# A change to a kernel

A Trainium2 kernel in raw Bass. Each change is traced through the code before it is run; then its result is given, and at the end why.

## The inputs

The reference program's inputs, by name, type and shape:

~~~text
x: float32 [4, 256, 64, 64]
L0_conv_qkv_w: float32 [768, 256, 1, 1]
L0_conv_qkv_g: float32 [768]
L0_conv_qkv_b: float32 [768]
L0_conv_qkv_m: float32 [768]
L0_conv_qkv_v: float32 [768]
L0_conv_proj_w: float32 [256, 256, 1, 1]
L0_conv_proj_g: float32 [256]
L0_conv_proj_b: float32 [256]
L0_conv_proj_m: float32 [256]
L0_conv_proj_v: float32 [256]
L0_conv_pe_w: float32 [256, 1, 7, 7]
L0_conv_pe_g: float32 [256]
L0_conv_pe_b: float32 [256]
L0_conv_pe_m: float32 [256]
L0_conv_pe_v: float32 [256]
L1_conv_w_off: float32 [27, 256, 3, 3]
L1_conv_b_off: float32 [27]
L1_conv_w_dcn: float32 [256, 256, 3, 3]
L1_conv_b_dcn: float32 [256]
~~~

## The kernel

This version passes the check below. Parts that the changes do not touch are left out, as marked.

~~~python
import numpy as np
import concourse.bass as bass
from concourse import mybir
from contextlib import ExitStack
F32 = mybir.dt.float32
F16 = mybir.dt.float16
I32 = mybir.dt.int32
ALU = mybir.AluOpType
ACT = mybir.ActivationFunctionType
AX = mybir.AxisListType
B, C, H, W = 4, 256, 64, 64
P = 128
KC = C // P
AREA = 4
NA = B * AREA
AN = H * W // AREA
HEADS, HD = 8, C // 8
HG, HQ = 2, 4
NT = AN // P
CH = AN // 512
# ... lines 21 to 26 left out
GH, GW = H + 3, W + 4
REC = 2 * C
TCH = 8
# ... lines 30 to 33 left out
QB, KB, PEB, PJB = 0, 2, 4, 6
class Chain:
    def __init__(self, eng, sem, base=0):
        self.eng, self.sem, self.base, self.n = eng, sem, base, 0
# ... lines 38 to 41 left out
    def wait(self, n=None):
        self.eng.wait_ge(self.sem, self.base + (self.n if n is None else n))
# ... lines 44 to 46 left out
def build(nc, xa, consts, bn, vbn, wq, wv, wp, toe, woff, boff, basep, wd, bd, out):
    top = ExitStack()
    with top:
# ... lines 50 to 53 left out
        def sem(name):
            return top.enter_context(nc.semaphore(name))
        s_gate = sem("s_pool_gate")
        ya_d = nc.dram_tensor("attn_out", (NA, P, KC, AN), F32).ap()
        v_d = nc.dram_tensor("v_pixel_major", (HG, NA, P, NT, P), F32).ap()
# ... lines 59 to 65 left out
        gn = sb(top, "gn", [P, NA, 4])
# ... lines 67 to 92 left out
        with ExitStack() as st:
# ... lines 94 to 103 left out
            with nc.Block() as block:
                @block.sync
                def _(sp):
# ... lines 107 to 114 left out
                def _(dve):
# ... lines 116 to 119 left out
                    dve.sem_inc(s_used, 2)
                    dve.wait_ge(s_cst, 32)
                    dve.tensor_scalar(bns[:, 3, :], bns[:, 3, :], BN_EPS, None, ALU.add).then_inc(s_bv, 1)
# ... lines 123 to 130 left out
                    first = ch.n
                    STEPS = AREA * KC * CH + KC
                    with dve.Fori(0, B) as b:
                        lp = Chain(dve, s_ch, b * STEPS + first)
                        for a in range(AREA):
# ... lines 136 to 140 left out
                            dve.sem_inc(s_used, 1)
# ... lines 142 to 151 left out
                def _(act):
# ... lines 153 to 155 left out
                    act.activation(rst[:, :, :], rst[:, :, :], ACT.Sqrt, bias=epst[:, :]).then_inc(s_std, 1)
                @block.tensor
                def _(pe):
# ... lines 159 to 162 left out
        with ExitStack() as st:
            wqk = sb(st, "wqk", [P, KC, 4, P])
            wvs = sb(st, "wvs", [P, KC, C])
            vsh = sb(st, "vsh", [P, C])
            ones = sb(st, "ones", [P, HD])
            xin = sb(st, "xin", [P, KC, AN])
            cur = sb(st, "cur", [P, 4])
            xn = sb(st, "xn", [P, KC, AN])
# ... lines 171 to 173 left out
            qs2 = sb(st, "qs", [98, 2, HG, HQ, AN], F16)
            ks2 = sb(st, "ks", [98, 2, HG, HQ, AN], F16)
            vt = sb(st, "vt", [P, HG, NT, P])
            nmx = sb(st, "nmx", [P, HG, HQ * NT, CH])
            nm = sb(st, "nm", [P, HG, HQ * NT])
            mhi = sb(st, "mhi", [HQ * NT, HG, P], F16)
            mlo = sb(st, "mlo", [HQ * NT, HG, P], F16)
            pr = sb(st, "pr", [P, NT, HQ, 512])
            psum = sb(st, "psum", [P, 2, HQ, 512])
            num = sb(st, "num", [P, CH, 512])
            vsc = num[:, 0, 0:C]
            dnm = sb(st, "dnm", [P, CH, 512])
            yo = sb(st, "yo", [P, CH, 512])
            vrow = yo[:, :, :].rearrange("p c (v n) -> p (c v) n", n=C)
            ering = [pb(st, f"ering{n}", [P, 512]) for n in range(2)]
            mring = [pb(st, f"mring{n}", [P, 512]) for n in range(3)]
            wbank = pb(st, "wbank", [P, 512])
            acc = pb(st, "acc", [P, 512])
            den = pb(st, "den", [P, 512])
            s_w = sem("s_w")
            s_ready, s_ksz = sem("s_setup_done"), sem("s_shift_rows")
            s_xin, s_cur, s_xn = sem("s_xin"), sem("s_cur"), sem("s_xn")
            s_qk, s_qke = sem("s_qk"), sem("s_qk_evac")
            s_v = sem("s_v")
            s_hl = sem("s_hilo")
            s_stk = [sem("s_stacked0"), sem("s_stacked1")]
            s_mm = sem("s_max_scores")
            s_mf = sem("s_max_taken")
            s_ve = sem("s_v_evac")
            s_nm, s_mt, s_ms = sem("s_nm"), sem("s_max_transposed"), sem("s_max_split")
            s_mrow = [sem("s_maxrow0"), sem("s_maxrow1")]
            s_s, s_e, s_pv = sem("s_scores"), sem("s_exp"), sem("s_pv")
# ... lines 206 to 232 stand in the diff
                return j * (HG * MXN) + (g * MXN + n)
            def qcount(j, g, n):
                return j * (HG * 2 * QKN) + (g * 2 * QKN + 2 * n)
            def share(slot, first, last, n):
                if not first <= slot < last:
                    return range(0)
                k = last - first
                return range(n * (slot - first) // k, n * (slot - first + 1) // k)
            def stack_rows(eng, j, odd, g, heads):
                for dst, r, src, t in ((qs2, 0, qkh, 0), (ks2, 0, qkh, 1), (qs2, 2, qkh, 0), (ks2, 1, qkh, 1),
                                       (qs2, 1, qkl, 0), (ks2, 2, qkl, 1)):
                    if src is qkl:
                        eng.wait_ge(s_hl, j * 4 + (2 * g + t + 1))
                    for h in heads:
                        eng.dma_start(dst[HD * r:HD * r + HD, odd, g, h, :], src[HD * h:HD * h + HD, t, :]
                                      ).then_inc(s_stk[g], 16)
            def over_areas(eng, body, NA=NA):
# ... lines 250 to 254 left out
            with nc.Block() as block:
                @block.sync
                def _(sp):
                    sp.dma_start(wqk[:, :, :, :], wq).then_inc(s_w, 16)
                    sp.dma_start(wvs[:, :, :], wv).then_inc(s_w, 16)
                    sp.dma_start(vrow, vbn.unsqueeze(0).broadcast_to([P, 4, C])).then_inc(s_w, 16)
                    def load_x(j):
                        src = xa[j:j + 1] if isinstance(j, int) else xa[bass.ds(j, 1)]
                        sp.dma_start(xin[:, :, :], src.rearrange("a p k n -> p (a k) n")).then_inc(s_xin, 16)
                    def stack(j, odd, g, heads=range(HQ)):
                        sp.wait_ge(s_qke, qcount(j, g, QKN))
                        stack_rows(sp, j, odd, g, heads)
                    def max_rows(j, odd, g):
                        sp.wait_ge(s_ms, j * (2 * HG) + (2 * g + 2))
                        for r, src in ((96, mhi), (97, mlo)):
                            sp.dma_start(qs2[r:r + 1, odd, g, :, :].rearrange("o h n -> o (h n)"),
                                         src[:, g, :]).then_inc(s_mrow[g], 16)
                    def store(dst, j, src, done):
                        to = dst[j:j + 1] if isinstance(j, int) else dst[bass.ds(j, 1)]
                        sp.dma_start(to.rearrange("a p t c -> p (a t) c"), src).then_inc(done, 16)
                    def store_out(i, g, c):
                        sp.wait_ge(s_yo, i * (HG * CH) + (g * CH + c + 1))
                        to = ya_d[i:i + 1] if isinstance(i, int) else ya_d[bass.ds(i, 1)]
                        sp.dma_start(to[:, :, g, c * 512:(c + 1) * 512].rearrange("a p n -> p (a n)"), yo[:, c, :]
# ... lines 279 to 287 stand in the diff
                            store_out(i - 1, 1, 1)
                        if not last:
                            stack(i + 1, 1 - odd, 0)
# ... lines 291 to 293 left out
                        if not last:
# ... lines 295 to 298 left out
                    for g in range(HG):
                        stack(0, 0, g, range(HQ // 2))
                    max_rows(0, 0, 0)
                    over_areas(sp, body)
                    store_out(NA - 1, 1, 1)
                    for c in range(CH):
                        sp.wait_ge(s_out[c], 16 * NA * HG)
                    sp.wait_ge(s_vout, 16 * HG * NA)
# ... lines 307 to 339 stand in the diff
                            gp.wait_ge(s_stk[0], j * STK + STK)
                        elif not isinstance(j, int) or j:
                            gp.wait_ge(s_stk[1], j * STK)
                        gp.sem_inc(s_gate, 1)
                        gp.tensor_tensor(qkl[:, t, :], qkf[:, t, :], qkh[:, t, :], ALU.subtract).then_inc(s_hl, 1)
                    def divide(i, g, c):
                        n = g * CH + c
                        gp.wait_ge(s_fin, i * (HG * CH) + (n + 1))
                        gp.wait_ge(s_rc, i * (HG * CH * RP) + (n + 1) * RP)
                        if g or not isinstance(i, int) or i:
                            gp.wait_ge(s_out[c], i * (16 * HG) + g * 16)
                        gp.sem_inc(s_gate, 1)
                        gp.tensor_tensor(yo[:, c, :], num[:, c, :], dnm[:, c, :], ALU.mult).then_inc(s_yo, 1)
# ... lines 353 to 375 stand in the diff
                    over_areas(gp, body)
                    divide(NA - 1, 1, 1)
                @block.scalar
                def _(act):
# ... lines 380 to 385 stand in the diff
                            act.wait_ge(s_qk, j * (2 * QKN) + (g * QKN + n + 1))
                            if n == 0 and (g or not isinstance(j, int) or j):
                                act.wait_ge(s_hl, j * 4 + 2 * g)
                                act.wait_ge(s_stk[1 - g], j * STK + g * STK)
                        col = (QB, KB)[t] + g
                        act.activation((qkf, qkh)[part][:, t, c * 512:(c + 1) * 512], wbank[:, :],
                                       ACT.Identity, bias=bsh[:, col:col + 1], scale=bsc[:, col:col + 1]
                                       ).then_inc(s_qke, 1)
                    def copy_num(i, g, c):
                        n = g * CH + c
                        act.wait_ge(s_pv, i * (HG * STEPS) + (g * STEPS + (c + 1) * NT + 1))
                        if n >= 2 or not isinstance(i, int) or i:
                            act.wait_ge(s_yo, i * (HG * CH) + (n - 1))
# ... lines 399 to 417 stand in the diff
                                    n = slot * 2 + x
# ... lines 419 to 426 stand in the diff
                                    copy_den(i, g, 0)
                                if not (first and g == 0):
                                    if slot == NUM_SLOT[1]:
# ... lines 430 to 437 stand in the diff
                                qk_evac(0, g, n, part)
                        act.wait_ge(s_qke, qcount(0, g, QKN))
                        stack_rows(act, 0, 0, g, range(HQ // 2, HQ))
                    over_areas(act, body)
                    copy_num(NA - 1, 1, 1)
                    copy_den(NA - 1, 1, 1)
                @block.vector
                def _(dve):
                    ch = Chain(dve, s_dv)
                    dve.wait_ge(s_w, 48)
                    dve.tensor_scalar(vrow[:, 3, :], vrow[:, 3, :], BN_EPS, None, ALU.add).then_inc(s_vs, 1)
                    dve.wait_ge(s_vs, 2)
                    ch.step(dve.reciprocal(vsh[:, :], vsc))
                    ch.step(dve.tensor_tensor(vsc, vrow[:, 0, :], vsh[:, :], ALU.mult))
                    ch.step(dve.tensor_tensor(vrow[:, 2, :], vrow[:, 2, :], vsc, ALU.mult))
                    ch.did(dve.tensor_tensor(vsh[:, :], vrow[:, 1, :], vrow[:, 2, :], ALU.subtract))
# ... lines 454 to 456 left out
                    dve.sem_inc(s_ready, 1)
# ... lines 458 to 464 left out
                    def max_parts(j, g):
                        dve.wait_ge(s_mt, j * HG + (g + 1))
                        dve.wait_ge(s_mrow[g], j * 32)
                        dve.tensor_scalar(mhi[:, g, :], wbank[0:HQ * NT, 0:P], 1.0 / MS, None,
                                          ALU.mult).then_inc(s_ms, 1)
                        dve.wait_ge(s_ms, j * (2 * HG) + (2 * g + 1))
                        dve.scalar_tensor_tensor(mlo[:, g, :], wbank[0:HQ * NT, 0:P], 1.0 / MS, mhi[:, g, :],
                                                 ALU.mult, ALU.subtract).then_inc(s_ms, 1)
                    def recip(i, g, c, part):
                        dve.wait_ge(s_dn, i * (HG * CH) + (g * CH + c + 1))
                        cols = slice(part * 512 // RP, (part + 1) * 512 // RP)
                        dve.reciprocal(dnm[:, c, cols], dnm[:, c, cols]).then_inc(s_rc, 1)
                    def body(i, odd, first, last):
                        for g in range(HG):
                            before = (i, 0, 1) if g else (i - 1, 1, 1)
                            for slot in range(SLOTS):
                                if not (g and last):
                                    mx = share(slot, 0, M_END, MXN)
                                    for n in mx[:1]:
# ... lines 484 to 505 stand in the diff
                                if 0 < slot - DEN_SLOT[1] <= RP and not (first and g == 0):
                                    recip(*before, slot - DEN_SLOT[1] - 1)
                    for n in range(MXN):
# ... lines 509 to 512 left out
                    for part in range(RP):
                        recip(NA - 1, 1, 1, part)
                @block.tensor
                def _(pe):
                    pe.wait_ge(s_w, 48)
# ... lines 518 to 543 stand in the diff
                        if n == 0:
                            pe.wait_ge(s_stk[g], j * STK + STK)
                        if n >= 3:
                            pe.wait_ge(s_mf, mcount(j, g, n - 2))
                        elif n == 0 and (g or not isinstance(j, int) or j):
                            pe.wait_ge(s_mf, mcount(j, g, 0))
                        pe.matmul(mring[n % 3][:, :], qs2[0:96, odd, g, h, t * P:(t + 1) * P],
                                  ks2[0:96, odd, g, h, c * 512:(c + 1) * 512], start=True, stop=True).then_inc(s_mm, 1)
# ... lines 552 to 558 stand in the diff
                            pe.wait_ge(s_qke, qcount(j, 1, QKN))
                        pe.transpose(wbank[0:HQ * NT, 0:P], nm[:, g, :], ident).then_inc(s_mt, 1)
                    def scores(i, odd, g, n):
                        c, m, h = n // (NT * HQ), n // HQ % NT, n % HQ
                        if n == 0:
                            pe.wait_ge(s_mrow[g], i * 32 + 32)
                        pe.wait_ge(s_e, i * (HG * EXN) + (E0 + g * EXN + n - 1))
                        pe.matmul(ering[n % 2][:, :], ks2[:, odd, g, h, m * P:(m + 1) * P],
                                  qs2[:, odd, g, h, c * 512:(c + 1) * 512], start=True, stop=True).then_inc(s_s, 1)
                    def weigh(i, g, step):
# ... lines 569 to 575 stand in the diff
                            mm = pe.matmul(acc[HD * h:HD * h + HD, :], vt[:, g, m, HD * h:HD * h + HD],
# ... lines 577 to 589 stand in the diff
                            before = (i, 0) if g else (i - 1, 1)
                            for slot in range(SLOTS):
                                units = list(() if g and last else share(slot, 0, M_END, MXN))
                                def pair(x):
                                    scores(i, odd, g, slot * 2 + x)
# ... lines 595 to 620 stand in the diff
                    for n in range(MXN):
                        max_unit(0, 0, 0, n)
                        if n >= MXN // 2 and n % 4 == 0 and n // 4 - MXN // 8 < QKN:
                            qk_tile(0, 1, n // 4 - MXN // 8)
                    max_transpose(0, 0, False)
# ... lines 626 to 633 stand in the diff
        keep = ExitStack()
        top.enter_context(keep)
        va = sb(keep, "va", [P, KC, B, PAIRS, P])
        with ExitStack() as st:
# ... lines 638 to 645 left out
            QUADS = 2 * TCH // 4
            TURNS = C // (2 * TCH)
# ... lines 648 to 650 left out
            with nc.Block() as block:
                @block.sync
                def _(sp):
                    def load_v(half, a):
                        src = v_d[half, a:a + 1] if isinstance(a, int) else v_d[half, bass.ds(a, 1)]
                        rows = slice(a * NT, a * NT + NT) if isinstance(a, int) else bass.ds(a * NT, NT)
                        sp.dma_start(va[:, half, :, :, :].rearrange("p b q c -> p (b q) c")[:, rows, :],
                                     src.rearrange("a p t c -> p (a t) c")).then_inc(s_va[half], 16)
                    def block_of(i, n):
                        sp.wait_ge(s_tp, i * QUADS + (n + 1) * QUADS // 2)
                        src = (toe[:, (i * 2 + n) * TCH:(i * 2 + n + 1) * TCH, :] if isinstance(i, int) else
                               toe[:, bass.ds(i * (2 * TCH) + n * TCH, TCH), :])
                        sp.dma_start(tb[n][:, :, :, :].rearrange("p c e w -> p c (e w)"), src).then_inc(s_t[n], 16)
# ... lines 664 to 698 left out
                def _(pe):
                    pe.sem_inc(s_tp, QUADS)
                    pe.wait_ge(s_vkz, 4)
                    with pe.Fori(0, TURNS) as i:
                        for q in range(QUADS):
                            if q % (QUADS // 2) == 0:
                                pe.wait_ge(s_t[q // (QUADS // 2)], i * 16 + 16)
                                pe.wait_ge(s_vc, i * 2 + q // (QUADS // 2) + 1)
                                for r in range(2):
                                    pe.wait_ge(s_vk[r], i * 2 + q // (QUADS // 2) + 1)
                            pe.wait_ge(s_te, i * QUADS + q + 1)
                            for c4 in range(4):
# ... lines 711 to 719 left out
                                mm = pe.matmul(
# ... lines 721 to 724 left out
                            mm.then_inc(s_tp, 1)
                @block.gpsimd
                def _(gp):
                    gp.memset(zero[:, :], 0.0).then_inc(s_z0, 1)
                    for half in range(2):
                        gp.wait_ge(s_va[half], 16 * NA)
                        gp.sem_inc(s_gate, 1)
                        with gp.Fori(half * TURNS // 2, (half + 1) * TURNS // 2) as i:
                            for n in range(2):
                                gp.wait_ge(s_tp, i * QUADS + (n + 1) * QUADS // 2)
                                gp.sem_inc(s_gate, 1)
# ... lines 736 to 738 left out
                def skew(eng, copy, r, i, half, n):
                    eng.wait_ge(s_tp, i * QUADS + (n + 1) * QUADS // 2)
                    rows = slice(W * r, W * r + W)
                    to, fr = (slice(0, PAIRS - 2), slice(2, PAIRS)) if r == 0 else (slice(2, PAIRS), slice(0, PAIRS - 2))
                    at = i * (2 * TCH) + (n * TCH - half * P)
                    cs = slice(at, at + TCH) if isinstance(i, int) else bass.ds(at, TCH)
                    copy(vk[rows, n, :, :, to].rearrange("p c b q -> p b q c"), va[rows, half, :, fr, cs]).then_inc(s_vk[r], 1)
                def evac(eng, copy, odd, i, half, after):
                    for n in range(2):
                        q = 2 * n + odd
                        eng.wait_ge(s_tp, i * QUADS + (QUADS + q + 1))
                        eng.wait_ge(s_te, i * QUADS + (q + 4))
                        at = i * (2 * TCH) + (q * 4 - half * P)
# ... lines 752 to 756 left out
                def turns(eng, copy, odd):
                    eng.wait_ge(s_va[0], 16 * NA)
                    for n in range(2):
                        skew(eng, copy, odd, 0, 0, n)
                    for half in range(2):
                        last = (half + 1) * TURNS // 2 - 1
                        with eng.Fori(half * TURNS // 2, last) as i:
                            evac(eng, copy, odd, i, half, half)
                        if half == 0:
                            eng.wait_ge(s_va[1], 16 * NA)
                        evac(eng, copy, odd, last, half, 1 if half == 0 else None)
                @block.vector
                def _(dve):
                    dve.sem_inc(s_te, 4)
# ... lines 771 to 775 left out
                def _(act):
                    turns(act, act.copy, 1)
        with ExitStack() as st:
# ... lines 779 to 796 left out
            with nc.Block() as block:
                @block.sync
                def _(sp):
# ... lines 800 to 802 left out
                    def slot(j):
                        return x1[:, :, j * AN:(j + 1) * AN] if isinstance(j, int) else x1[:, :, bass.ds(j * AN, AN)]
                    def load_x(j, odd):
                        sp.wait_ge(s_pin, j + 1)
                        sp.dma_start(slot(j), area(xa, j)).then_inc(s_xr[odd], 16)
                    def step(i, odd, first, last, more=True):
# ... lines 809 to 814 left out
                        sp.dma_start(area(x1_d, i), slot(i)).then_inc(s_x1o, 16)
# ... lines 816 to 825 left out
                    sp.wait_ge(s_x1o, 16 * NA)
                @block.gpsimd
                def _(gp):
                    vtile = va[:, :, :, :, :].rearrange("p k b q c -> p k (b q) c")
                    with gp.Fori(0, NA) as i:
                        gp.wait_ge(s_tr, i * NTL)
                        gp.sem_inc(s_gate, 1)
# ... lines 833 to 836 left out
                def _(pe):
                    pe.wait_ge(s_w, 16)
                    def turn(j):
                        pe.wait_ge(s_pin, j + 1)
                        for n in range(NTL):
# ... lines 842 to 844 left out
                            for t in range(4):
                                mm = pe.transpose(ptr[n][:, t * P:(t + 1) * P],
                                                  pin[:, k, c * 4 + t, :], ident)
                            mm.then_inc(s_tr, 1)
                    def step(i, odd, first, last):
                        if not last:
                            turn(i + 1)
                        for n in range(NTL):
                            c, o = n // KC, n % KC
                            pe.wait_ge(s_y, i * NTL + (CH + c + 1))
                            if not first:
                                pe.wait_ge(s_pje, i * NTL + (n + 1 - NTL))
                            for k in range(KC):
                                mm = pe.matmul(ppj[n][:, :], wpj[:, k, o, :],
                                               pes[:, odd, k, c * 512:(c + 1) * 512], start=k == 0, stop=k == KC - 1)
                            mm.then_inc(s_pj, 1)
# ... lines 861 to 866 left out
                def _(act):
                    def conv(j, odd):
                        for n in range(NTL):
# ... lines 870 to 873 left out
                            act.activation(pes[:, odd, k, c * 512:(c + 1) * 512], ptr[n][:, :], ACT.Identity,
                                           bias=bsh[:, PEB + k:PEB + k + 1], scale=bsc[:, PEB + k:PEB + k + 1]
                                           ).then_inc(s_pes, 1)
                    def step(i, odd, first, last):
                        if not last:
                            conv(i + 1, 1 - odd)
                        for n in range(NTL):
# ... lines 881 to 884 left out
                            act.activation(pj[:, o, c * 512:(c + 1) * 512], ppj[n][:, :], ACT.Identity,
                                           bias=bsh[:, PJB + o:PJB + o + 1], scale=bsc[:, PJB + o:PJB + o + 1]
# ... lines 887 to 890 left out
                    act.activation(rst[:, :, :], rst[:, :, :], ACT.Sqrt, bias=epst[:, :]).then_inc(s_std, 1)
                @block.vector
                def _(dve):
                    def add_attention(j, odd):
                        dve.wait_ge(s_ya[odd], j * 8 + (16 - 8 * odd))
                        for n in range(NTL):
                            k, c = n // CH, n % CH
                            sl = slice(c * 512, (c + 1) * 512)
# ... lines 899 to 901 left out
                    def step(i, odd, first, last):
# ... lines 903 to 909 left out
                        for n in range(NTL):
                            c, o = n // KC, n % KC
                            sl = slice(c * 512, (c + 1) * 512)
                            dve.wait_ge(s_pje, i * NTL + (n + 1))
                            dve.tensor_tensor(tile(n), pj[:, o, sl], tile(n), ALU.add).then_inc(s_x1, 1)
# ... lines 915 to 927 left out
                    dve.wait_ge(s_ch, NA)
# ... lines 929 to 935 left out
        with ExitStack() as st:
# ... lines 937 to 965 left out
            def normalise(eng, b, a, k):
                eng(image(b, k)[:, a * AN:(a + 1) * AN], gn[:, b * AREA, 2 * k:2 * k + 1],
                    gn[:, b * AREA, 2 * k + 1:2 * k + 2]).then_inc(s_n[k], 1)
            ZEROED = 2
            with nc.Block() as block:
                @block.sync
                def _(sp):
# ... lines 973 to 975 left out
                    for b in range(B):
                        for a in range(AREA):
                            sp.wait_ge(s_px, (b * AREA + a + 1) * (NT // 2))
                            for r in range(2):
                                for up in range(2):
                                    first = ((16 * a + r + 1 + up) * GW + 2) * REC + (0 if up else C)
# ... lines 982 to 984 left out
                    for a in range(2):
                        sp.wait_ge(s_tab[a], 16 * 4 * NA // 2)
                @block.gpsimd
                def _(gp):
# ... lines 989 to 996 left out
                def _(pe):
                    pe.wait_ge(s_c, 48)
                    pe.wait_ge(s_z, ZEROED)
                    def turn(b, a):
                        for k in range(KC):
                            pe.wait_ge(s_n[k], b * AREA + a + 1)
                        for h in range(NT // 2):
                            if a or b:
                                pe.wait_ge(s_px, (b * AREA + a - 1) * (NT // 2) + h + 1)
                            for t in range(2):
                                p0 = a * AN + (2 * h + t) * P
                                for k in range(KC):
                                    mm = pe.transpose(pt[h][:, t, k * P:(k + 1) * P], image(b, k)[:, p0:p0 + P], ident)
                            mm.then_inc(s_pt, 1)
                    for a in range(AREA):
                        turn(0, a)
                    for b in range(B):
                        for a in range(AREA):
# ... lines 1015 to 1020 left out
                            for tap in taps:
                                dy, dx = tap // 3 - 1, tap % 3 - 1
                                x0, x1n = max(0, -dx), W - max(0, dx)
                                for j in range(4):
                                    y = 8 * (4 * g + j)
                                    y0, y1 = max(0, -dy - y), min(8, H - dy - y)
                                    mm = pe.matmul(po[g][32 * j:32 * j + 32, :].rearrange(
# ... lines 1028 to 1032 left out
                            if k == KC - 1:
                                mm.then_inc(s_om, 1)
                        for g in range(2):
# ... lines 1036 to 1038 left out
                            for t in range(4):
                                mm = pe.transpose(px[g][:, t, :], om[:, g, t * P:(t + 1) * P], ident)
                            mm.then_inc(s_omt, 1)
                @block.scalar
                def _(act):
# ... lines 1044 to 1046 left out
                    def area(b, a):
# ... lines 1048 to 1050 left out
                        for h in range(NT // 2):
                            act.wait_ge(s_pt, (b * AREA + a) * (NT // 2) + h + 1)
                            act.copy(pix[:, a % 2, 2 * h:2 * h + 2, :], pt[h][:, :, :]).then_inc(s_px, 1)
# ... lines 1054 to 1071 left out
                def _(dve):
# ... lines 1073 to 1112 left out
        with ExitStack() as st:
# ... lines 1114 to 1136 left out
            with nc.Block() as block:
                @block.sync
                def _(sp):
# ... lines 1140 to 1336 left out
~~~

## The check

Each version is built for the chip and then run in the instruction-level simulator with its race detector on. The run must end, and the outputs must be finite and agree with the reference within bounds. A version can fail by a data race, a semaphore race, a deadlock, NaN or inf, wrong values, a read of memory that it has not written, or a refusal by the build. The simulator fills memory that was never written with NaN and refuses most reads of bytes that still belong to an earlier tile. The race detector takes semaphore waits and drains, with what follows from them, as order. Queue order serves between TensorE's matmuls and transposes, except in the row-tile case below; on another engine it does not order a compute instruction's write after an earlier compute instruction's read, whatever the distance. It also counts as data races, when nothing orders them, two engines on one PSUM bank and 32-partition quadrant, reads included; two matmuls from different row tiles of one tiling mode into one bank and quadrant; and two Pool instructions in which different Q7 cores both read or both write the same 16 partitions, the cores being counted from each operand's start partition. A wait on an engine's compute instruction covers its earlier compute instructions. Most reads of SBUF or PSUM bytes last written under another tensor's name are refused, padding included.

## Change 1, to the kernel above

~~~diff
--- before.py
+++ after.py
@@ -206,27 +206,31 @@
             s_fin, s_yo = sem("s_acc_copied"), sem("s_yo")
             s_out, s_vout = [sem("s_att_out0"), sem("s_att_out1")], sem("s_v_out")
             s_pn, s_dv = sem("s_pool_norm"), sem("s_dve_chain2")
-            s_pa, s_p3 = sem("s_pair_added"), sem("s_third_added")
+            s_add = sem("s_added")
             s_den, s_dn, s_rc = sem("s_den"), sem("s_den_copied"), sem("s_recip")
             s_vs = sem("s_vstd")
             QKN = 2 * CH
+            NXN = CH * KC
             MXN = HQ * NT * CH
             EXN = NT * HQ * CH
-            V_AT = (1, NT + 1)
-            QK_TILES = tuple(range(NT + 2, NT + 9, 2))
-            QK_SLOTS = tuple(n + 1 for n in QK_TILES)
-            M_END = NT * HQ - 4
+            NV = NT // 2
+            V_SLOT = (2, 4, 6, 8)
+            QK_SLOT = ((10, 12, 14, 16), (2, 6, 10, 14))
+            NORM_SLOT = (9, 9, 10, 10)
+            M_END = NT * HQ - 6
+            T_SLOT = M_END + 2
             SLOTS = NT * HQ
             STEPS = NT * CH
-            SUMS = STEPS // 2
-            QUADS = SUMS // 2
-            CQ = QUADS // CH
-            DEN_AT = 14
-            NUM_SLOT = (SLOTS // CH + 1, 1)
-            DEN_SLOT = (DEN_AT + 8 * (CQ - 1) + 1, DEN_AT + 8 * (QUADS - 1) + 1 - SLOTS)
+            SUMS = ((0, 4), (4, 4), (8, 4), (12, 4))
+            NS = len(SUMS)
+            ADDS = sum(n - 1 for _, n in SUMS)
+            ADDED = [sum(n - 1 for _, n in SUMS[:k + 1]) for k in range(NS)]
+            ADD_OF = [ADDED[k] - (n - 1) + max(m, 1) for k, (_, n) in enumerate(SUMS) for m in range(n)]
+            CHUNK_SUMS = (2, NS)
+            DEN_AT = (13, 21, 29, SLOTS + 5)
+            NUM_SLOT = (18, 2)
+            DEN_SLOT = (22, 6)
             RP = 4
-            Y_SUM = (2, 0)
-            QL_SUM = 1
             STK = 16 * 6 * HQ
             E0 = 1024
             def mcount(j, g, n):
@@ -279,9 +283,9 @@
                                      ).then_inc(s_out[c], 16)
                     def body(i, odd, first, last):
                         if not last:
-                            sp.wait_ge(s_xn, i + 1)
+                            sp.wait_ge(s_xn, (i + 1) * NXN)
                             load_x(i + 1)
-                        sp.wait_ge(s_ve, i * NT + NT)
+                        sp.wait_ge(s_ve, i * NV + NV)
                         for g in range(HG):
                             store(v_d[g], i, vt[:, g, :, :], s_vout)
                         if not first:
@@ -307,33 +311,20 @@
                 @block.gpsimd
                 def _(gp):
                     gp.memset(ones[:, :], 1.0).then_inc(s_ready, 1)
-                    def normalise(j):
-                        src = gn[:, j:j + 1, :] if isinstance(j, int) else gn[:, bass.ds(j, 1), :]
-                        gp.tensor_copy(cur[:, :], src.rearrange("p a s -> p (a s)")).then_inc(s_cur, 1)
-                        gp.wait_ge(s_cur, j + 1)
-                        gp.wait_ge(s_xin, j * 16 + 16)
+                    gp.wait_ge(s_ready, 1)
+                    def add(i, g, k, x):
+                        first, n = SUMS[k]
+                        q, done = g * NS + k, g * ADDS + ADDED[k] - (n - 1) + x
+                        total = psum[:, q % 2, :, :].rearrange("p h n -> p (h n)")
+                        part = [pr[:, (first + y) % NT, :, :].rearrange("p h n -> p (h n)") for y in range(n)]
+                        gp.wait_ge(s_e, i * (HG * EXN) + (E0 + g * EXN + (first + x + 1) * HQ))
+                        if x == 1:
+                            if q >= 2 or not isinstance(i, int) or i:
+                                gp.wait_ge(s_den, i * (HG * NS) + (q - 1))
+                        else:
+                            gp.wait_ge(s_add, i * (HG * ADDS) + (done - 1))
                         gp.sem_inc(s_gate, 1)
-                        for k in range(KC):
-                            gp.tensor_scalar(xn[:, k, :], xin[:, k, :], cur[:, 2 * k:2 * k + 1],
-                                             cur[:, 2 * k + 1:2 * k + 2], ALU.mult, ALU.add).then_inc(s_pn, 1)
-                        gp.wait_ge(s_pn, j * KC + KC)
-                        gp.sem_inc(s_xn, 1)
-                    def add_quad(i, g, k):
-                        total = psum[:, k % 2, :, :].rearrange("p h n -> p (h n)")
-                        part = [pr[:, (4 * k + x) % NT, :, :].rearrange("p h n -> p (h n)") for x in range(4)]
-                        gp.wait_ge(s_e, i * (HG * EXN) + (E0 + g * EXN + (4 * k + 2) * HQ))
-                        if k >= 2 or g or not isinstance(i, int) or i:
-                            gp.wait_ge(s_den, i * (HG * QUADS) + (g * QUADS + k - 1))
-                        gp.sem_inc(s_gate, 1)
-                        gp.tensor_tensor(total, part[0], part[1], ALU.add).then_inc(s_pa, 1)
-                        gp.wait_ge(s_e, i * (HG * EXN) + (E0 + g * EXN + (4 * k + 3) * HQ))
-                        gp.wait_ge(s_pa, i * (HG * SUMS) + (g * SUMS + 2 * k + 1))
-                        gp.sem_inc(s_gate, 1)
-                        gp.tensor_tensor(total, total, part[2], ALU.add).then_inc(s_p3, 1)
-                        gp.wait_ge(s_e, i * (HG * EXN) + (E0 + g * EXN + (4 * k + 4) * HQ))
-                        gp.wait_ge(s_p3, i * (HG * QUADS) + (g * QUADS + k + 1))
-                        gp.sem_inc(s_gate, 1)
-                        gp.tensor_tensor(total, total, part[3], ALU.add).then_inc(s_pa, 1)
+                        gp.tensor_tensor(total, part[0] if x == 1 else total, part[x], ALU.add).then_inc(s_add, 1)
                     def split(j, g, t):
                         gp.wait_ge(s_qke, qcount(j, g, (t + 1) * CH))
                         if g:
@@ -353,23 +344,23 @@
                     def body(i, odd, first, last):
                         for g in range(HG):
                             before = (i, 0, 1) if g else (i - 1, 1, 1)
-                            for k in range(QUADS):
-                                add_quad(i, g, k)
-                                if k == 0 and g == 0 and not last:
-                                    gp.wait_ge(s_v, i * NT + NT)
-                                    gp.sem_inc(s_gate, 1)
-                                    normalise(i + 1)
-                                if k == Y_SUM[1] and not (first and g == 0):
-                                    divide(*before)
-                                if k == Y_SUM[0]:
-                                    divide(i, g, 0)
-                                if not last and k == QL_SUM:
-                                    for t in range(2):
-                                        split(i + 1, g, t)
-                    normalise(0)
+                            for x in range(1, 4):
+                                add(i, g, 0, x)
+                            if not (first and g == 0):
+                                divide(*before)
+                            for x in range(1, 4):
+                                add(i, g, 1, x)
+                            if not last:
+                                split(i + 1, g, 0)
+                            add(i, g, 2, 1)
+                            if not last:
+                                split(i + 1, g, 1)
+                            for x in range(2, 4):
+                                add(i, g, 2, x)
+                            divide(i, g, 0)
+                            for x in range(1, 4):
+                                add(i, g, 3, x)
                     gp.memset(ks2[96:98, :, :, :, :], MS).then_inc(s_ksz, 1)
-                    gp.wait_ge(s_ksz, 1)
-                    gp.sem_inc(s_gate, 1)
                     for g in range(HG):
                         for t in range(2):
                             split(0, g, t)
@@ -380,6 +371,21 @@
                     act.sem_inc(s_e, E0)
                     act.wait_ge(s_vs, 1)
                     act.activation(vsc, vrow[:, 3, :], ACT.Sqrt).then_inc(s_vs, 1)
+                    def scales(j):
+                        src = gn[:, j:j + 1, :] if isinstance(j, int) else gn[:, bass.ds(j, 1), :]
+                        if not isinstance(j, int) or j:
+                            act.wait_ge(s_xn, j * NXN)
+                        act.copy(cur[:, :], src.rearrange("p a s -> p (a s)")).then_inc(s_cur, 1)
+                    def normalise(j, n):
+                        c, k = n // KC, n % KC
+                        if n == 0:
+                            act.wait_ge(s_cur, j + 1)
+                            act.wait_ge(s_xin, j * 16 + 16)
+                            if not isinstance(j, int) or j:
+                                act.wait_ge(s_v, j * NV)
+                        sl = slice(c * 512, (c + 1) * 512)
+                        act.activation(xn[:, k, sl], xin[:, k, sl], ACT.Identity, bias=cur[:, 2 * k + 1:2 * k + 2],
+                                       scale=cur[:, 2 * k:2 * k + 1]).then_inc(s_xn, 1)
                     def qk_evac(j, g, n, part):
                         t, c = n // CH, n % CH
                         if part == 0:
@@ -399,19 +405,20 @@
                         act.copy(num[:, c, :], acc[:, :]).then_inc(s_fin, 1)
                     def copy_den(i, g, c):
                         n = g * CH + c
-                        act.wait_ge(s_den, i * (HG * QUADS) + (g * QUADS + (c + 1) * CQ))
+                        act.wait_ge(s_den, i * (HG * NS) + (g * NS + CHUNK_SUMS[c]))
                         if n >= 2 or not isinstance(i, int) or i:
                             act.wait_ge(s_yo, i * (HG * CH) + (n - 1))
                         act.copy(dnm[:, c, :], den[:, :]).then_inc(s_dn, 1)
                     def weights_free(i, g, step):
                         act.wait_ge(s_pv, i * (HG * STEPS) + (g * STEPS + step - NT + 2))
-                        if step % 2 == 0:
-                            act.wait_ge(s_pa, i * (HG * SUMS) + (g * SUMS + (step - NT) // 2 + 1))
+                        old = step - NT if step >= NT else step + NT
+                        act.wait_ge(s_add, i * (HG * ADDS) + (g * ADDS + ADD_OF[old] - (0 if step >= NT else ADDS)))
                     def body(i, odd, first, last):
                         for g in range(HG):
                             before = (i, 0, 1) if g else (i - 1, 1, 1)
                             for slot in range(SLOTS):
                                 step = slot // 2
+                                tile = QK_SLOT[g].index(slot - 1) if slot - 1 in QK_SLOT[g] and not last else None
                                 if slot % 2 == 0 and not (first and g == 0 and step < NT):
                                     weights_free(i, g, step)
                                 for x in range(2):
@@ -419,8 +426,8 @@
                                     act.wait_ge(s_s, i * (HG * EXN) + (g * EXN + n + 1))
                                     act.activation(pr[:, step % NT, n % HQ, :], ering[n % 2][:, :],
                                                    ACT.Exp).then_inc(s_e, 1)
-                                    if x == 0 and not last and slot in QK_SLOTS:
-                                        qk_evac(i + 1, g, QK_SLOTS.index(slot), 0)
+                                    if x == 0 and tile is not None:
+                                        qk_evac(i + 1, g, tile, 0)
                                 if slot == NUM_SLOT[0]:
                                     copy_num(i, g, 0)
                                 if slot == DEN_SLOT[0]:
@@ -430,8 +437,17 @@
                                         copy_num(*before)
                                     if slot == DEN_SLOT[1]:
                                         copy_den(*before)
-                                if not last and slot in QK_SLOTS:
-                                    qk_evac(i + 1, g, QK_SLOTS.index(slot), 1)
+                                if tile is not None:
+                                    qk_evac(i + 1, g, tile, 1)
+                                if g == 0 and not last:
+                                    if slot == 0:
+                                        scales(i + 1)
+                                    for n in range(NXN):
+                                        if slot == NORM_SLOT[n]:
+                                            normalise(i + 1, n)
+                    scales(0)
+                    for n in range(NXN):
+                        normalise(0, n)
                     for g in range(HG):
                         for n in range(QKN):
                             for part in range(2):
@@ -484,22 +500,24 @@
                                         max_chunk(i + g, 1 - g, n)
                                 else:
                                     mx = ()
-                                if g == 0:
-                                    if slot == V_AT[0]:
+                                if g == 0 and slot in V_SLOT:
+                                    t = V_SLOT.index(slot)
+                                    if t == 0:
                                         dve.wait_ge(s_vout, i * 32)
-                                    for t in share(slot, *V_AT, NT):
-                                        dve.wait_ge(s_v, i * NT + (t + 1))
-                                        if not first:
-                                            dve.wait_ge(s_pv, i * (HG * STEPS) + (t + 2 - NT))
-                                        dve.tensor_tensor(vt[:, :, t, :], wbank[:, 0:C].rearrange("p (g c) -> p g c", g=HG),
-                                                          vsh[:, :].rearrange("p (g c) -> p g c", g=HG), ALU.add
-                                                          ).then_inc(s_ve, 1)
+                                    dve.wait_ge(s_v, i * NV + (t + 1))
+                                    if not first:
+                                        dve.wait_ge(s_pv, i * (HG * STEPS) + (2 * t - 5))
+                                    dve.tensor_tensor(
+                                        vt[:, :, 2 * t:2 * t + 2, :],
+                                        wbank[:, :].rearrange("p (t g c) -> p g t c", t=2, g=HG),
+                                        vsh[:, :].rearrange("p (g c) -> p g c", g=HG).unsqueeze(2).broadcast_to(
+                                            [P, HG, 2, P]), ALU.add).then_inc(s_ve, 1)
                                 if not (g and last):
                                     for n in mx[1:]:
                                         max_chunk(i + g, 1 - g, n)
                                     if slot == M_END - 1:
                                         max_all(i + g, 1 - g)
-                                    if slot == M_END + 1:
+                                    if slot == T_SLOT + 1:
                                         max_parts(i + g, 1 - g)
                                 if 0 < slot - DEN_SLOT[0] <= RP:
                                     recip(i, g, 0, slot - DEN_SLOT[0] - 1)
@@ -518,26 +536,28 @@
                     pe.sem_inc(s_pv, 1)
                     def qk_tile(j, g, n):
                         t, c = n // CH, n % CH
-                        if g == 0 and n == 0:
-                            pe.wait_ge(s_xn, j + 1)
+                        if g == 0 and t == 0:
+                            pe.wait_ge(s_xn, j * NXN + (c + 1) * KC)
                         if n or (g and isinstance(j, int) and j == 0):
                             pe.wait_ge(s_qke, qcount(j, g, n))
                         elif g:
                             pe.wait_ge(s_ms, j * (2 * HG))
                         elif not isinstance(j, int) or j:
-                            pe.wait_ge(s_ve, j * NT)
+                            pe.wait_ge(s_ve, j * NV)
                         for k in range(KC):
                             mm = pe.matmul(wbank[:, :], wqk[:, k, 2 * g + t, :],
                                            xn[:, k, c * 512:(c + 1) * 512], start=k == 0, stop=k == KC - 1)
                         mm.then_inc(s_qk, 1)
-                    def v_tile(i, t):
+                    def v_pair(i, t):
                         if t:
-                            pe.wait_ge(s_ve, i * NT + t)
+                            pe.wait_ge(s_ve, i * NV + t)
                         else:
                             pe.wait_ge(s_ms, i * (2 * HG) + 2)
-                        for k in range(KC):
-                            mm = pe.matmul(wbank[:, 0:C], xn[:, k, t * P:(t + 1) * P], wvs[:, k, :],
-                                           start=k == 0, stop=k == KC - 1)
+                        for u in range(2):
+                            at = (2 * t + u) * P
+                            for k in range(KC):
+                                mm = pe.matmul(wbank[:, u * C:(u + 1) * C], xn[:, k, at:at + P], wvs[:, k, :],
+                                               start=k == 0, stop=k == KC - 1)
                         mm.then_inc(s_v, 1)
                     def max_unit(j, odd, g, n):
                         h, t, c = n // (NT * CH), n // CH % NT, n % CH
@@ -552,7 +572,7 @@
                     def max_transpose(j, g, last):
                         pe.wait_ge(s_nm, j * HG + (g + 1))
                         if g and last:
-                            pe.wait_ge(s_ve, j * NT + NT)
+                            pe.wait_ge(s_ve, j * NV + NV)
                         elif g:
                             pe.wait_ge(s_qke, qcount(j + 1, 0, QKN))
                         else:
@@ -569,7 +589,7 @@
                         c, m = step // NT, step % NT
                         pe.wait_ge(s_e, i * (HG * EXN) + (E0 + g * EXN + (step + 1) * HQ))
                         if g == 0 and c == 0:
-                            pe.wait_ge(s_ve, i * NT + (m + 1))
+                            pe.wait_ge(s_ve, i * NV + (m // 2 + 1))
                         if m == 0 and (g or c or not isinstance(i, int) or i):
                             pe.wait_ge(s_fin, i * (HG * CH) + (g * CH + c))
                         for h in range(HQ):
@@ -577,13 +597,15 @@
                                            pr[:, m, h, :], start=m == 0, stop=m == NT - 1, tile_position=(0, HD * h))
                         mm.then_inc(s_pv, 1)
                     def denominators(i, g, k):
-                        pe.wait_ge(s_pa, i * (HG * SUMS) + (g * SUMS + 2 * k + 2))
-                        if k % CQ == 0 and (g or k or not isinstance(i, int) or i):
-                            pe.wait_ge(s_dn, i * (HG * CH) + (g * CH + k // CQ))
+                        q = g * NS + k
+                        c = 0 if k < CHUNK_SUMS[0] else 1
+                        opens, closes = k in (0, CHUNK_SUMS[0]), k + 1 in CHUNK_SUMS
+                        pe.wait_ge(s_add, i * (HG * ADDS) + (g * ADDS + ADDED[k]))
+                        if opens and (g or c or not isinstance(i, int) or i):
+                            pe.wait_ge(s_dn, i * (HG * CH) + (g * CH + c))
                         for h in range(HQ):
-                            mm = pe.matmul(den[HD * h:HD * h + HD, :], ones[:, :], psum[:, k % 2, h, :],
-                                           start=k % CQ == 0, stop=k % CQ == CQ - 1,
-                                           tile_position=(0, HD * h))
+                            mm = pe.matmul(den[HD * h:HD * h + HD, :], ones[:, :], psum[:, q % 2, h, :],
+                                           start=opens, stop=closes, tile_position=(0, HD * h))
                         mm.then_inc(s_den, 1)
                     def body(i, odd, first, last):
                         for g in range(HG):
@@ -595,26 +617,24 @@
                                     if x < len(units):
                                         max_unit(i + g, odd if g == 0 else 1 - odd, 1 - g, units[x])
                                 pair(0)
-                                if g == 0:
-                                    for t in share(slot, *V_AT, NT):
-                                        v_tile(i, t)
-                                if (slot - DEN_AT) % 8 == 0:
-                                    k = (slot - DEN_AT) // 8
-                                    if k >= 0:
-                                        denominators(i, g, k)
-                                    elif not (first and g == 0):
-                                        denominators(*before, k + QUADS)
+                                if g == 0 and slot in V_SLOT:
+                                    v_pair(i, V_SLOT.index(slot))
                                 pair(1)
-                                if not last and slot in QK_TILES:
-                                    qk_tile(i + 1, g, QK_TILES.index(slot))
-                                if slot % 2:
-                                    if slot > 1:
-                                        weigh(i, g, slot // 2 - 1)
-                                    elif not (first and g == 0):
-                                        weigh(*before, STEPS - 1)
+                                if not last and slot in QK_SLOT[g]:
+                                    qk_tile(i + 1, g, QK_SLOT[g].index(slot))
+                                if slot % 2 == 1:
+                                    for step in (slot // 2 - 1,):
+                                        if step >= 0:
+                                            weigh(i, g, step)
+                                        elif not (first and g == 0):
+                                            weigh(*before, STEPS + step)
+                                if slot in DEN_AT:
+                                    denominators(i, g, DEN_AT.index(slot))
+                                if slot + SLOTS in DEN_AT and not (first and g == 0):
+                                    denominators(*before, DEN_AT.index(slot + SLOTS))
                                 for n in units[2:]:
                                     max_unit(i + g, odd if g == 0 else 1 - odd, 1 - g, n)
-                                if slot == M_END and not (g and last):
+                                if slot == T_SLOT and not (g and last):
                                     max_transpose(i + g, 1 - g, last)
                     for n in range(QKN):
                         qk_tile(0, 0, n)
@@ -626,8 +646,9 @@
                     pe.wait_ge(s_ready, 2)
                     pe.wait_ge(s_ksz, 1)
                     over_areas(pe, body)
-                    weigh(NA - 1, 1, STEPS - 1)
-                    for k in range((SLOTS - 1 - DEN_AT) // 8 + 1, QUADS):
+                    for step in (STEPS - 2, STEPS - 1):
+                        weigh(NA - 1, 1, step)
+                    for k in range(3, NS):
                         denominators(NA - 1, 1, k)
         idx = sb(top, "idx", [P, GROUPS + 1, UNITS], I32)
         wts = sb(top, "wts", [P, GROUPS + 1, UNITS, 4])
~~~

### Trace

1. The diff in order.
- Constants: NXN=4, NV=4, V_SLOT, QK_SLOT, NORM_SLOT, M_END=26, T_SLOT=28, SUMS, NS=4, ADDS=12, CHUNK_SUMS, DEN_AT. `s_add` replaces `s_pa` and `s_p3`.
- SP: waits on `s_xn` and `s_ve` rescaled.
- Pool: `normalise` and `add_quad` removed, `add` new, a wait on `s_ready` new, the wait on `s_ksz` removed, body reordered.
- ACT: `scales` and `normalise` new (cur, xn, xin), `copy_den` and `weights_free` recounted, QK evacuations moved.
- DVE: V evacuated in pairs from wbank into vt, `max_parts` at slot 29.
- PE: `v_pair`, `qk_tile`, `weigh`, `denominators` (den, psum) and slot placement changed. The tail after `over_areas` now weighs two steps.

2. Constants by hand: NT=8, CH=2, STEPS=16, SLOTS=32, EXN=64. ADDED=[3,6,9,12]. ADD_OF=[1,1,2,3,4,4,5,6,7,7,8,9,10,10,11,12]. SUMS covers steps 0-15 once. The table is consistent.

3. Pool start. Lines: `gp.memset(ones[:, :], 1.0).then_inc(s_ready, 1)`, then the new `gp.wait_ge(s_ready, 1)`. Who else increments `s_ready`? The vector block has `dve.sem_inc(s_ready, 1)` after its setup chain. PE uses `pe.wait_ge(s_ready, 2)`, which needs both and is unambiguous. The new wait asks for 1. The memset can bring the value to 1, and so can DVE. Is DVE's increment ordered after the Pool wait? DVE's printed lines before it wait on `s_w` 48 (SP's DMAs), `s_vs` 2 (DVE and ACT) and its own chain, and none of them depends on Pool. Three lines just before the increment are left out. On the printed lines the increment is concurrent with both the memset and the wait. A wait that passes therefore does not show that the memset finished: this is a wait that two different increments can meet.

4. Pool adds. `add(i,g,k,1)` with q=g*4+k waits `s_den` >= i*8+q-1, so the sum of two turns earlier has been read by PE. For q=2 this is 1, and for q=0, i=1 it is 7. x=2 and x=3 wait for `s_add` done-1; for k=0, g=0 done is 2 and 3, so the waits are 1 and 2. `s_e` for k=1, x=3 is E0+32, the exponentials of steps 0-7. Each RAW and each psum reuse closes.

5. `weights_free`: step 8 overwrites pr[0], old=0, and waits `s_add` 1, which is the add that reads parts 0 and 1. Step 0 of g=1 has old=8 and waits 12+7-12=7, the add of steps 8 and 9. Step 7 has old=15 and waits 12. PE's read is covered by the `s_pv` wait. Closed.

6. Could the new order deadlock? Pool's `divide(*before)` comes after sum 0. It needs `s_rc` from DVE slots 7-10, after `copy_den` at slot 6, after PE's denominators at slot 5, which need only the previous group's 12 adds. ACT next needs sum 1's first add at slot 24. `split` t=0 needs tiles evacuated by slot 13 in g=0, and t=1 by slot 17. PE's sum 2 at slot 29 needs exponentials up to slot 23. No cycle.

7. `normalise` on ACT at slots 9, 9, 10, 10 waits `s_v` >= j*4, the four V pairs ending at PE slot 8, so xn is free. `qk_tile` at slot 10 waits `s_xn` j*4+2, chunk 0 only, and slot 12 waits j*4+4. SP reloads xin only after `s_xn` (i+1)*4. `scales` waits `s_xn` j*4 before overwriting cur, and its readers wait `s_cur`. The bias and scale are [P,1] fp32 operands. Closed.

8. `v_pair`: matmuls with start=True fill columns 0-255, then 256-511 of wbank. The second start clears written bits but not data (the Trainium skill, "PSUM — Partial Sum Buffer"), and the first half is already complete. DVE then overwrites vt tiles 2t and 2t+1 after `s_pv` >= i*32+2t-5. Step 2t+9 of the previous g=1 brings exactly i*32+2t-5, so both readers are done. `weigh` waits m//2+1 pairs. The 3-D free patterns match: [P,2,2,128] on all three operands. Closed.

9. wbank hand-over: `max_transpose` at slot 28 of g=0 waits for all four QK evacuations (slot 17). The next QK tile, at g=1 slot 2, waits `s_ms` j*4, met by `max_parts` at slot 29. V pair 0 waits `s_ms` i*4+2. Closed.

10. Denominators: k=0 opens and k=1 closes chunk 0; k=2 and k=3 do chunk 1. DEN_AT gives slots 13, 21, 29, and 37, which is slot 5 of the next group. The tail `range(3, NS)` runs k=3 once. `copy_den` waits g*4+2 and g*4+4. Closed.

11. `weigh` placement. Slot 1 gives step -1, so 15 of the previous group; slot 3 gives 0; slot 31 gives 14. The tail now runs `for step in (STEPS - 2, STEPS - 1)`, that is 14 and 15. Is 14 already done in the last area's g=1? Yes, at slot 31. The second pass adds m=6 of chunk 1 into acc again. Counts: `s_pv` starts at 1 and reaches 512 after the body's step 14 of area 15, then 513 after the duplicate. `copy_num(NA - 1, 1, 1)` waits for 15*32+16+16+1=513, so it may read acc while step 15 still writes it. This is a data race at the very end, with wrong values behind it.

12. Removed `s_ksz` wait on Pool: the memset writes ks2 rows 96-97 while the splits touch qkf, qkh and qkl. PE waits `s_ksz` itself. Closed.

13. Weighing. Two faults stand. The duplicate step 14 comes at the end of the second block's last area. The ambiguous `gp.wait_ge(s_ready, 1)` stands at the start of that block and is present on every schedule, since DVE's increment has no printed order against it. It is met first, so the forecast is a semaphore race, with the data race on acc next.

Verdict before the run: it fails with a semaphore race (chance of passing: 2 in 100).

### Result

The version failed with a semaphore race.

~~~text
SemaphoreRace: DVE (I-3838) increments semaphore 114:s_setup_done from 1 to 2 and is not ordered after Pool (I-617)'s wait for it >= 1, which can be met by Pool (I-615) (incremented it to 1) and also by this update: on hardware the wait may pass after either.
~~~

## Trying a fix

Step 3: `s_setup_done` is `s_ready`, I-615 the `ones` memset, I-617 the wait, I-3838 DVE's increment. The idle `s_pn` can order the memsets, whose partitions 96-111 different Q7 cores write. The `s_ksz` wait before the splits returns for that hazard; step 11's duplicate goes.

~~~diff
--- before.py
+++ after.py
@@ -311,6 +311,7 @@
                 @block.gpsimd
                 def _(gp):
-                    gp.memset(ones[:, :], 1.0).then_inc(s_ready, 1)
-                    gp.wait_ge(s_ready, 1)
+                    gp.memset(ones[:, :], 1.0).then_inc(s_pn, 1)
+                    gp.wait_ge(s_pn, 1)
+                    gp.sem_inc(s_ready, 1)
                     def add(i, g, k, x):
                         first, n = SUMS[k]
@@ -362,4 +363,6 @@
                                 add(i, g, 3, x)
                     gp.memset(ks2[96:98, :, :, :, :], MS).then_inc(s_ksz, 1)
+                    gp.wait_ge(s_ksz, 1)
+                    gp.sem_inc(s_gate, 1)
                     for g in range(HG):
                         for t in range(2):
@@ -647,6 +650,5 @@
                     pe.wait_ge(s_ksz, 1)
                     over_areas(pe, body)
-                    for step in (STEPS - 2, STEPS - 1):
-                        weigh(NA - 1, 1, step)
+                    weigh(NA - 1, 1, STEPS - 1)
                     for k in range(3, NS):
                         denominators(NA - 1, 1, k)
~~~

Only the `ones` memset raises `s_pn`, so Pool's wait has one source; `s_ready` still reaches 2 for PE. The `s_ksz` wait orders the `ks2` memset before the splits on other Q7 cores. Without the duplicate, `s_pv` reaches 513 only after step 15. No wait closes a cycle. What remains is a fault in the new slot order that the first message hid, or a left-out use of `s_pn`; both look unlikely. Chance of passing: 86 in 100.

The patched version passed the check.

The pass confirms that the three edits together satisfy the check; the patched version was not run on a chip. It cures the reported fault: on the printed lines Pool's wait now has one source, and PE's wait for 2 is kept. The `s_ksz` and tail hunks were not run alone, so neither is proven separately. Given up is the overlap of the `ks2` memset with the first splits; the new order of slots stays.

## Why change 1 failed

The rule is that an increment which a wait for at least a count did not count, but which can meet the wait too, must be ordered after the wait, or after the increments that the wait counted. DVE's increment is ordered after neither Pool's wait nor the `ones` memset. In the passing kernel Pool had no wait on `s_ready`, and PE's `pe.wait_ge(s_ready, 2)` needs both increments, so their order does not matter.

On a chip Pool's wait may really pass before the memset ends, as the message says. Pool never reads `ones`, and PE's read in `denominators` still follows the wait for 2. What an early pass leaves open is the order between the memsets of `ones` and `ks2[96:98]`, which different Q7 cores write in partitions 96-111. Its effect on a chip was not run.

The trace in hindsight. The forecast was right, by the real cause. Step 3 decided it. Step 12 is false to call the removed `s_ksz` wait closed. It compares only tensors, but Q7 cores are counted from the operand's start partition: in the memset of `ks2[96:98]` core 0 writes in partitions 96-111, and in a split's write of `qkl[:, t, :]` core 6 does. With the wait gone nothing printed orders the first split after that memset, which the check counts as a data race; the patched version puts `gp.wait_ge(s_ksz, 1)` back. No run shows that fault by itself. Step 6 is false where it says that ACT next needs sum 1's first add at slot 24. `copy_den(i, g, 0)` at slot 22 already needs the whole of sum 1, since it waits for PE's `denominators` at slot 21, which wait for six adds of the group. Those adds need exponentials only up to slot 15, so its finding of no cycle holds. The result settles step 3's doubt over the three left-out lines before DVE's increment: they hold nothing that orders it after Pool's wait.

Step 11's second fault recounts correctly. `s_pv` stands at 1+480+16+15=512 after the body, so the repeated step 14 makes 513, exactly what `copy_num(NA - 1, 1, 1)` awaits, while step 15 may still write `acc`. In the patched version the tail weighs only `STEPS - 1`. No run shows that fault by itself either.

To carry over. When a change adds a wait for a low count on a semaphore that another engine also raises, check whether that other increment can meet the wait too, and if it can, whether it is ordered after the wait or after the increments that the wait counts; a wait for the full sum on the same semaphore does not share this hazard.
